# A change to a kernel

A Trainium2 kernel in raw Bass. Each change is traced through the code before it is run; then its result is given, and at the end why.

## The inputs

From the reference program:

~~~python
kernel_name = 'mk_flamingo_gated_d1_seqx_r4_7e499d'
~~~

The reference program's inputs, by name, type and shape:

~~~text
x: float32 [16, 128, 512]
ctx_2048: float32 [16, 128, 512]
g_xattn: float32 [1]
g_ffn: float32 [1]
L0_xattn_gamma: float32 []
L0_ffn_down_w: float32 [512, 256]
L0_ffn_down_b: float32 [256]
L0_ffn_up_w: float32 [256, 512]
L0_ffn_up_b: float32 [512]
L0_ffn_router_w: float32 [512, 8]
L0_ffn_router_b: float32 [8]
L0_ffn_shared_w1: float32 [256, 256]
L0_ffn_shared_b1: float32 [256]
L0_ffn_shared_w2: float32 [256, 256]
L0_ffn_shared_b2: float32 [256]
L0_ffn_core_w: float32 [512, 512]
L0_ffn_core_b: float32 [512]
L0_ffn_e0_w1: float32 [256, 256]
L0_ffn_e0_b1: float32 [256]
L0_ffn_e0_w2: float32 [256, 256]
L0_ffn_e0_b2: float32 [256]
L0_ffn_e1_w1: float32 [256, 512]
L0_ffn_e1_b1: float32 [512]
L0_ffn_e1_w2: float32 [512, 256]
L0_ffn_e1_b2: float32 [256]
L0_ffn_e2_w1: float32 [256, 768]
L0_ffn_e2_b1: float32 [768]
L0_ffn_e2_w2: float32 [768, 256]
L0_ffn_e2_b2: float32 [256]
L0_ffn_e3_w1: float32 [256, 1024]
L0_ffn_e3_b1: float32 [1024]
L0_ffn_e3_w2: float32 [1024, 256]
L0_ffn_e3_b2: float32 [256]
L0_ffn_e4_w1: float32 [256, 256]
L0_ffn_e4_b1: float32 [256]
L0_ffn_e4_w2: float32 [256, 256]
L0_ffn_e4_b2: float32 [256]
L0_ffn_e5_w1: float32 [256, 512]
L0_ffn_e5_b1: float32 [512]
L0_ffn_e5_w2: float32 [512, 256]
L0_ffn_e5_b2: float32 [256]
L0_ffn_e6_w1: float32 [256, 768]
L0_ffn_e6_b1: float32 [768]
L0_ffn_e6_w2: float32 [768, 256]
L0_ffn_e6_b2: float32 [256]
L0_ffn_e7_w1: float32 [256, 1024]
L0_ffn_e7_b1: float32 [1024]
L0_ffn_e7_w2: float32 [1024, 256]
L0_ffn_e7_b2: float32 [256]
~~~

## The kernel

This version passes the check below. Parts that the changes do not touch are left out, as marked.

~~~python
from contextlib import ExitStack
import numpy as np
import concourse.bass as bass
from concourse import mybir
F32 = mybir.dt.float32
F16 = mybir.dt.float16
U32 = mybir.dt.uint32
I32 = mybir.dt.int32
ALU = mybir.AluOpType
ACT = mybir.ActivationFunctionType
AX = mybir.AxisListType
P = 128
B, D, L = 16, 128, 512
NH, DH = 8, 16
QUADS = NH // 2
LB = L // P
# ... lines 17 to 19 left out
E = len(HID)
LAT = 256
# ... lines 22 to 39 left out
G4 = 4
NG = B // G4
BLK = 256
ROWS = B * D
REGION = ROWS + BLK
DUMP = E * REGION
HALVES = [1 if t <= 4 else 2 for t in TILES[:E]]
HBASE = [sum(HALVES[:e]) for e in range(E)]
NJ = (2 * ROWS // BLK + E - 1) * 2 - HALVES.count(1)
K2_LT, K2_ONE, K2_J, K2_H, K2_BASE, K2_PACK = 0, 64, 128, 192, 200, 208
# ... lines 50 to 52 left out
META = 16
ROW = 2 * LAT + 2 * META
class Tally:
    def __init__(self, sem, step=1):
        self.sem, self.step, self.value, self.at = sem, step, 0, {}
    def plan(self, *key, n=1):
        self.value += self.step * n
        self.at[key] = self.value
# ... lines 61 to 64 left out
    def wait(self, tally, *key, apart=False):
        if key not in tally.at:
            assert self.turn is None and key[0] < 0
            return
        v = tally.at[key]
        if self.turn is not None:
            later = (key[0] + self.period,) + key[1:]
            v = v + self.turn * (tally.at[later] - v)
            if apart or self.apart:
                v = self.eng.to_reg(v)
                self.eng.wait_ge(self.setup.sem, self.setup.value)
        self.eng.wait_ge(tally.sem, v)
# ... lines 77 to 107 left out
def constants():
# ... lines 109 to 123 left out
    low = np.arange(P)[:, None] < np.arange(P)[None, :]
# ... lines 125 to 134 left out
def program(nc, x, ctx_kv, gx, gf, gamma, wall, bcol, b2, rw, rb, upb, coreb, const, ones, out):
    x1s = nc.dram_tensor("x1_rows", [B, P, L], F32, kind="Internal").ap()
    us = nc.dram_tensor("u_rows", [B, P, L], F32, kind="Internal").ap()
    sq = nc.dram_tensor("q_scratch", [B, P, PARTS, L], F16, kind="Internal").ap()
    sk = nc.dram_tensor("k_scratch", [B, P, PARTS, L], F16, kind="Internal").ap()
# ... lines 140 to 143 left out
        sem = lambda n: whole.enter_context(nc.semaphore(n))
# ... lines 145 to 168 left out
def attention(nc, c, keep, sb, ps, sem, x, ctx_kv, gx, gf, gamma, wall, const, ones, x1s, us, sq, sk, sd):
    cst, whi, wlo, gate = keep["cst"], keep["whi"], keep["wlo"], keep["gate"]
    ident = cst[:, K_ID:K_ID + P]
    A = lambda n, s, d=F32: sb(n, s, d, c)
# ... lines 173 to 179 left out
        own = [A(f"{n}{i}", [P, 2, QUADS // 2, L], F16) for n in ("QS", "KS")]
# ... lines 181 to 186 left out
    QS, KS, VT = zip(*pair)
# ... lines 188 to 204 left out
    T = lambda n, step=1: Tally(sem(n), step)
# ... lines 206 to 214 left out
    t_max, t_dve, t_pool = T("dve_max"), T("dve_small"), T("pool")
    t_cst.plan("all")
    t_lead, t_lead_k = T("dve_lead"), T("act_lead")
    for what in ("veps", "qf", "qh", "ql"):
# ... lines 219 to 315 left out
    def sync(sp, tail):
        def stack(ck, b, g, side):
            scr, dst, stored = ((sq, QS[b % 2], t_sq), (sk, KS[b % 2], t_sk))[side]
            ck.wait(stored, b)
            ck.wait(t_ring, b - 2, "st", 4 * g + 3, 3)
            for a in range(2):
                src = scr[ck.index(b)].rearrange("(n a g d) r q -> g a (d r) n q", a=2, g=2, d=DH)[g, a]
                sp.dma_start(dst[HALF * a:HALF * a + K_QK, g, :, :], src).then_inc(t_stk[g][b % 2].sem, 16)
# ... lines 324 to 337 left out
        def load_weights(ck, n):
            ck.wait(t_pool, n - 2, "wlo")
            sp.dma_start(wst[n % 2], wall[:, bass.ds(ck.index(n) * WCH, WCH)]).then_inc(t_wl[n % 2].sem, 16)
        def body(ck, w):
            b, t, s = w + 1, w - 2, w - 3
            if w < 0:
                load_x(ck, 0)
                for dst, src in ((gate[:, 0:1], gx.partition_broadcast(P)),
                                 (gate[:, 1:2], gf.partition_broadcast(P))):
                    sp.dma_start(dst, src).then_inc(t_gates.sem, 16)
# ... lines 348 to 376 left out
            elif b < B:
                for side in (1, 0):
                    scr, hl, high, t_, last = ((sq, qhl, 0, t_sq, "ql"), (sk, khl, 1, t_sk, "kl"))[side]
                    ck.wait(t_pool, b, last)
# ... lines 381 to 422 left out
        over_windows(sp, body, tail, apart=True)
    def tensor(pe, tail):
# ... lines 425 to 429 left out
        def body(ck, w):
            if w < 0:
                return
            for kind, b, *rest in pe_jobs(w):
# ... lines 434 to 444 left out
                elif kind == "st":
                    s, j = rest
                    g, lb = s // 4, s % 4
# ... lines 448 to 456 left out
                elif kind == "pv":
                    s, half = rest
                    g, lb = s // 4, s % 4
# ... lines 460 to 478 left out
                else:
# ... lines 480 to 484 left out
                    for n in range(2):
                        lb = 2 * a + n
# ... lines 487 to 489 left out
    def scalar(act, tail):
        act.dma_start(ct[0], ctx_kv[0]).then_inc(t_c[0].sem, 16)
        act.wait_ge(t_c[0].sem, t_c[0].at[0,])
        act.copy(khl[0][:, 1, :], ct[0]).then_inc(t_lead_k.sem, 1)
# ... lines 494 to 507 left out
        def value_sums(ck, b, s):
            ck.wait(t_pv, b, s)
            ck.wait(t_pool, b - 1, "nb")
            ck.wait(t_ds, b - 1)
            act.copy(U[s // 4][:, :], pv[:, :]).then_inc(t_ev.sem, 1)
        def body(ck, w):
# ... lines 514 to 516 left out
            for kind, b, *rest in pe_jobs(w):
# ... lines 518 to 526 left out
                bank = ring[place[key] % 3]
                ck.wait(t_ring, *key)
                if kind == "st":
# ... lines 530 to 532 left out
                    act.activation(Pb[4 * (s % 2) + j][:, :], bank[:, :], ACT.Exp).then_inc(t_use.sem, 1)
# ... lines 534 to 539 left out
                elif kind == "m":
                    g, = rest
                    ck.wait(t_m[g], b - 1)
                    act.mul(mrow[g][:, :], bank[0:16, 0:P], -1.0).then_inc(t_use.sem, 1)
# ... lines 544 to 610 left out
    def gpsimd(pool, tail):
        pool.memset(minus_half[:, :], -0.5).then_inc(t_vt.sem, 1)
        def job(ck, b, what):
# ... lines 614 to 623 left out
            elif what == "num":
                ck.wait(t_pool, b, "nb")
# ... lines 626 to 738 left out
    def free_sums(eng):
        eng.wait_ge(t_pool.sem, t_pool.at[B - 1, "nb"])
# ... lines 741 to 751 left out
def ffn(nc, c, keep, sb, ps, sem, ends, x1s, us, bcol, b2, rw, rb, upb, coreb, const, out):
    cst, whi, wlo, gate = keep["cst"], keep["whi"], keep["wlo"], keep["gate"]
    ident = cst[:, K_ID:K_ID + P]
    A = lambda n, s, d=F32: sb(n, s, d, c)
    X, XA, u = keep["X"], keep["XA"], keep["u"]
    gsc = nc.dram_tensor("g_rows", [DUMP + BLK, ROW // 2], F32, kind="Internal").ap()
    ysum = nc.dram_tensor("y_sums", [2 * (ROWS + BLK), LAT], F32, kind="Internal").ap()
    by_token = ysum.rearrange("(t p s) c -> p t s c", p=P, s=2)
    xbs = nc.dram_tensor("xb_rows", [B, P, L], F32, kind="Internal").ap()
    uh, ul = A("uh", [P, LB, L], F16), A("ul", [P, LB, L], F16)
    bc, b2s, rws, rbb, tb, lp, gb, zs, Z = (keep[n] for n in ("bc", "b2s", "rws", "rbb", "tb", "lp", "gb", "zs", "Z"))
    uf = A("uf", [P, LB, L])
    gbs = u[:, :, :].rearrange("p t q -> p (t q)").bitcast(F16)
    gbh, gbl = (gbs[:, k * NT * 32:(k + 1) * NT * 32].rearrange("p (n c) -> p n c", c=32) for k in range(2))
    gf_, gh, gl = A("gf", [P, 2, L]), A("gh", [P, 2, L], F16), A("gl", [P, 2, L], F16)
    lg, pe_, pp, t8, t8i = A("lg", [P, G4, E]), A("pexp", [P, G4, E]), A("pp", [P, G4, E]), A("top", [P, G4, 8]), A("topi", [P, G4, 8], U32)
    red = A("red", [P, 8, G4])
    ef, m1, m2 = A("ef", [P, 2, G4]), A("m1", [P, G4, E]), A("m2", [P, G4, E])
    Gp, ident16 = A("Gp", [P, G4, 32 * STACK]), A("id16", [P, P], F16)[:, :]
    ms, csum, carry = A("msum", [P, G4, E], F16), A("csum", [P, E]), A("carry", [P, NG + 1, E], F16)
    cs2, tabs, GT = A("cst2", [P, NCONST2]), A("tabs", [P, 8 * sum(HALVES)]), [A(f"GT{i}", [32 * STACK, L], F16) for i in range(2)]
    Zs = Z[:, :].bitcast(F16)[0:32 * STACK, 0:LAT]
    lower, everyone = (cs2[:, n:n + P // 2].bitcast(F16) for n in (K2_LT, K2_ONE))
    rk, pk, slf = A("rk", [P, G4, E]), A("pk", [P, 2, G4, E]), A("slf", [P, 2, G4])
    Ga, Gb = pk[:, 0], pk[:, 1]
    slots, gat = A("slots", [P, NG, 2, G4], U32), A("gat", [P, 2, G4])
    nf, nz, ni, nb = A("nf", [P, E]), A("nz", [P, E], I32), A("ni", [P, E], I32), A("nb", [P, E], I32)
# ... lines 779 to 781 left out
    meta = [A(f"meta{i}", [P, 2, META]) for i in range(4)]
# ... lines 783 to 788 left out
    sah = [b2s[:, :].bitcast(F16), A("sah1", [P, L], F16)[:, :]]
    sal = [A(f"sal{i}", [P, L], F16)[:, :] for i in range(2)]
    rows = [A(f"rows{i}", [P, ROW // 2])[:, :].bitcast(F16) for i in range(2)]
    guh, gul = A("guh", [P, LB, L], F16), A("gul", [P, LB, L], F16)
    XB = A("XB", [P, G4, L])
    ysb = [A(f"ysb{i}", [P, 2, LAT]) for i in range(2)]
    acc = A("acc", [P, B, LAT])
# ... lines 796 to 806 left out
    lane = lambda n: acc[:, 2 * (n % 8):2 * (n % 8) + 2, :]
    blank = flat(u)[:, 0:ROW].rearrange("p (a c) -> p a c", a=2)
    xl = [uf[:, k, :] for k in range(LB)] + [gf_[:, 0, :], gf_[:, 1, :], flat(gh).bitcast(F32), flat(gl).bitcast(F32)]
    xl += [XA[:, k, :] for k in range(G4)]
    oh, ol = ([flat(v)[:, i * 1024:(i + 1) * 1024].rearrange("p (k q) -> p k q", k=2) for i in range(2)] for v in (uh, ul))
    Y = [ps(f"Y{i}", [P, G4, LAT], c) for i in range(2)]
    EH = [ps(f"EH{i}", [P, 2, L], c) for i in range(2)]
    H = [EH[i // 2][:, i % 2, :] for i in range(4)]
    N = [Y[i // 2][:, 2 * (i % 2):2 * (i % 2) + 2, :].rearrange("p t q -> p (t q)") for i in range(4)]
    RT = [Y[1][:, 2 * i:2 * i + 2, :].rearrange("p t q -> p (t q)").bitcast(F16) for i in range(2)]
    EY = [Y[1][:, 2 * i:2 * i + 2, :] for i in range(2)]
    T = lambda n, step=1: Tally(sem(n), step)
# ... lines 819 to 824 left out
    t_pe, t_act, t_dve, t_pool = T("f_pe"), T("f_act"), T("f_dve"), T("f_pool")
# ... lines 826 to 828 left out
    t_zr = T("zero_rows", 16)
    t_gt = [T(f"block_in{i}", 16) for i in range(4)]
    t_mt = [T(f"meta_in{i}", 16) for i in range(4)]
    t_ad = [T(f"y_added{i}", 16) for i in range(2)]
    t_as, t_dz = T("sums_out", 16), T("dump_zero", 16)
    t_dz.plan("all", n=B + 2)
    t_al = [T(f"sums_in{n}", 16) for n in range(8)]
    t_xl = [T(f"xb_in{i}", 16) for i in range(12)]
    t_o = T("f_out", 16)
    R_ = lambda names: [("r", n) for n in names]
    route_a = [f"max{t}" for t in range(G4)] + [f"idx{t}" for t in range(G4)] + ["ef", "m1", "m2", "ms", "cs", "ca"]
    route_p = ["psum", "prcp", "q2", "p2s", "dz"]
    route_b = ["rk", "p1", "p2", "sl", "su"]
    route_c = ["g1", "g2", "G1", "G2", "Gi", "G"]
    route_t = ["pn", "pr", "pq"]
    tables = ["nf", "nz", "ni", "nb", "H", "c1", "c2", "c3", "ex", "dx", "A", "M1", "r1", "M2", "r2", "pki", "D", "valid",
              "e", "h", "t", "f", "b", "sub", "ro0", "ro1", "ro2", "ro", "wo0", "wo", "bo0", "bo"]
    four = lambda name: [(name, k) for k in range(4)]
    def seq(engine, r):
        cur = lambda ops: [(r, *o) for o in ops if r < NG]
        old = lambda ops: [(r - 1, *o) for o in ops if r > 0]
        if r == 0:
            return [(0, *o) for o in {
                "pe": four("uT") + [("lg", 0), ("lt", 0), ("h", 0), ("h", 1), ("rk", 0)] + four("rt") + [("gt", 0)],
                "act": [("pexp", 1), ("e2", 0), ("h", 0), ("h", 1)] + four("gu") + four("guh") + four("row") + [("gt", 0)],
                "dve": four("uf") + [("lpc", 0)] + four("ul") + R_(["lred", "lb", "lmx", "lsub", "lcl"] + route_a + route_p) +
                       [("gl", 0), ("gl", 1)] + R_(route_c) + four("meta") + R_(route_b) + [("gul", 0), ("gul", 1), ("gtl", 0), ("gul", 2), ("gul", 3)],
                "pool": four("uhp") + [("gh", 0), ("gh", 1)] + four("sc"),
            }[engine]]
        last = r == NG - 1
        older = lambda ops: [(r - 2, *o) for o in ops if r > 1]
        if engine == "pe":
            ahead = cur(four("uT")) + older([("y", 1)]) + old([("a", 0), ("a", 1)]) + \
                cur([("lg", 0), ("lt", 0), ("h", 0), ("h", 1), ("rk", 0)] + ([("tot", 0)] if last else [])) + \
                (old([("y", 0)]) + cur(four("rt")) + old([("core", 0)]) if last else old([("y", 0), ("core", 0)]) + cur(four("rt"))) + \
                cur([("gt", 0)]) + old([("core", 1), ("core", 2)])
            if last:
                return ahead + old([("y", 1)]) + cur([("a", 0), ("a", 1)]) + old([("core", 3)]) + cur([("y", 0), ("y", 1)])
            return ahead + old([("core", 3)])
        if engine == "act":
            ahead = cur([(n, k) for k in range(LB) for n in ("uT", "uh")]) + old([("a", 0), ("sah", 0)]) + cur([("lg", 0)]) + \
                old([("a", 1), ("sah", 1)]) + older([("acc", 0), ("acc", 1)]) + cur([("pexp", 1), ("h", 0), ("gh", 0), ("h", 1), ("gh", 1), ("e2", 0)]) + \
                cur(four("row") + [("gt", 0)] + four("gu"))
            if last:
                return ahead + old([("acc", 0), ("acc", 1)]) + cur([("a", 0), ("sah", 0), ("a", 1), ("sah", 1)] + four("guh") + [("acc", 0), ("acc", 1)])
            return ahead + cur(four("guh"))
        if engine == "dve":
            low = lambda i: cur([("gl", i)]) if r == 1 else []
            ahead = cur(four("ul")) + old([("sal", 0)]) + cur(R_(["lred", "lb", "lmx", "lsub", "lcl"] + route_a)) + low(0) + \
                cur(R_(route_t + route_p)) + low(1) + cur(R_(route_b)) + (cur(R_(tables[:2])) if last else []) + \
                cur(R_(route_c) + four("meta")) + old([("sal", 1), ("core", 0)]) + cur([("gtl", 0)]) + old([("core", 1)]) + \
                (cur(R_(tables[2:])) if last else []) + old([("core", 2)])
            return ahead + (cur([("sal", 0), ("sal", 1)]) if last else []) + old([("core", 3)]) + cur(four("gul"))
        return cur(([("gl", 0), ("gl", 1)] if r > 1 else []) + four("sc"))
    ENGINES = (("pe", t_pe), ("act", t_act), ("dve", t_dve), ("pool", t_pool))
    BODIES = range(NG)
    for name, tally in ENGINES:
        for o in [o for r in BODIES for o in seq(name, r)]:
            if o[1] != "sc":
                tally.plan(*o)
    for r in range(NG):
        t_xx[r % 2].plan(r)
        t_uu[r % 2].plan(r)
        for t in range(G4):
            scattered(r, t).plan(r, t, n=2)
        if r < NG - 1:
            t_xs.plan(r, n=G4)
    early = {(0, "uT", k): k for k in range(LB)}
    early |= {(0, "lg", 0): 0, (0, "lt", 0): 1, (0, "h", 0): 2, (0, "h", 1): 3}
    moved = {(t_act, (0, "lg", 0)): (t_dve, (0, "lpc", 0))}
    for o in [(r, *o) for r in range(NG) for o in (("sah", 0), ("sah", 1), ("pexp", 1), ("e2", 0))]:
        moved[t_pool, o] = t_act, o
    for o in [(r, "gh", k) for r in range(1, NG) for k in range(2)]:
        moved[t_pool, o] = t_act, o
    for o in [(r, "gl", k) for r in range(2, NG) for k in range(2)]:
        moved[t_dve, o] = t_pool, o
    for k in range(LB):
        moved[t_act, (0, "uT", k)] = t_dve, (0, "uf", k)
        moved[t_act, (0, "uh", k)] = t_pool, (0, "uhp", k)
    ring = []
    for o in [o for r in BODIES for o in seq("pe", r) if o not in early]:
        if o[1] in ("uT", "lg", "lt", "h", "a", "gt", "core", "rk", "tot"):
            ring.append(o)
    place = {o: n for n, o in enumerate(ring)}
    bank = lambda *o: N[early[o]] if o in early else H[place[o] % 4]
    t_ah, t_sum = T("f_high"), T("f_sum")
    for j in range(NJ):
# ... lines 916 to 924 left out
    t_dve.plan("E", NJ - 1, "y")
    for j in range(NJ + 1):
        if j < NJ:
# ... lines 928 to 932 left out
    for j in range(NJ):
# ... lines 934 to 937 left out
    C_ORDER = list(range(12, 16)) + list(range(12))
    FIN, TURN = "fin", "ot"
    C_STEPS = [(TURN, 0), (TURN, 1)]
    for n in range(B):
        C_STEPS += [(FIN, n)] + ([(TURN, n + 2)] if n + 2 < B else [])
    for i in range(G4):
        t_pe.plan(NG - 1, "core", i)
        t_dve.plan(NG - 1, "core", i)
    sum_of = lambda n: t_sum if n < G4 else t_pool
# ... lines 947 to 953 stand in the diff
        else:
            t_dve.plan("C", n, FIN)
            t_o.plan("C", n)
    token = lambda n: Y[n % 4 // 2][:, 2 * (n % 2), :].rearrange("p (k q) -> p k q", k=2)
    piece = lambda v, n: v[n // G4 % 2][:, :, n % G4 * P:(n % G4 + 1) * P]
    where = {t: (xl[n], n) for n, t in enumerate(C_ORDER[4:])}
    for n, t in enumerate(C_ORDER[4:]):
        t_xl[n].plan(t)
    def summands(n):
        one, two = (lane(n)[:, k, :] for k in range(2))
        return one, one, two
    t_z, t_zd, t_zp = T("f_z"), T("f_zd"), T("f_zp")
    def wait(eng, tally, *key):
        tally, key = moved.get((tally, key), (tally, key))
        if key in tally.at:
            eng.wait_ge(tally.sem, tally.at[key])
        else:
            assert key[0] in (-1, NG) or key[0] == "C" and key[1] < 0, key
    def sync(sp):
# ... lines 973 to 1000 left out
        def spare_zeros():
            for lane_ in range(2):
                sp.dma_start(by_token[:, B:B + 2, lane_, :], zrow.unsqueeze(1).broadcast_to([P, 2, LAT])).then_inc(t_dz.sem, 16)
        def zeros_out(ck, w):
            sp.dma_start(by_token[:, ck.index(w), 1, :], zrow).then_inc(t_dz.sem, 16)
        def tables_in():
            for dst, src in ((b2s[:, :], b2), (rws[:, :, :], rw), (tb[:, :], upb.partition_broadcast(P)),
                             (lp[:, :], coreb.partition_broadcast(P)),
                             (rbb[:, :, :], rb.unsqueeze(0).broadcast_to([G4, E]).partition_broadcast(P))):
                sp.dma_start(dst, src).then_inc(t_in.sem, 16)
        def rest():
            last_x1, last_u = ends["late"]["sync"]
            load_u(2)
            last_u()
            last_x1()
            load_u(3)
            def sums(r):
                wait(sp, t_act, r, "acc", 1)
                sp.dma_start(by_token[:, G4 * r:G4 * r + G4, 0, :], acc[:, G4 * r:G4 * r + G4, :]).then_inc(t_as.sem, 16)
            blocks = lambda d: d.rearrange("(a p) c -> p a c", p=P)
            def fillers():
# ... lines 1022 to 1028 stand in the diff
            for r in range(NG - 1):
                if 1 <= r < NG - 2:
                    load_x(r + 1)
                if r == NG - 2:
                    sp.wait_ge(t_zd.sem, 10)
                    sp.dma_start(blocks(gsc[DUMP:DUMP + BLK, :]), blank).then_inc(t_zr.sem, 16)
                for t in range(G4):
                    if r == 0 and t == 1:
# ... lines 1037 to 1046 left out
            def all_rows_out():
# ... lines 1048 to 1051 left out
                sp.wait_ge(t_zr.sem, 16 * (E + 1))
            place_of = lambda j: sp.value_load(ro[0:1, j:j + 1], min_val=0, max_val=DUMP)
            def load(j, at):
                if j >= 4:
                    wait(sp, t_pe, "E", j - 4, "h", 1)
                sp.dma_start_transpose(gT[j % 4], gsc[bass.ds(at, BLK), 0:LAT].bitcast(F16)).then_inc(t_gt[j % 4].sem, 16)
# ... lines 1058 to 1060 left out
                sp.dma_start(meta[j % 4][:, :, :], blocks(gsc[bass.ds(at, BLK), LAT:LAT + META])).then_inc(t_mt[j % 4].sem, 16)
# ... lines 1062 to 1073 left out
            xloads = C_ORDER[4:12]
            for j in range(NJ - 3):
                load(j + 3, place_of(j + 3))
                if j == 4:
                    load_x(NG - 1)
                if j >= 3 and j % 3 == 0 and xloads:
                    t = xloads.pop(0)
# ... lines 1081 to 1092 stand in the diff
            for n, t in enumerate(C_ORDER):
                wait(sp, t_dve, "C", n, FIN)
                sp.dma_start(out[t], XB[:, t - 12, :] if t >= 12 else where[t][0]).then_inc(t_o.sem, 16)
                if n + 8 < B:
                    load_sums(n + 8)
            sp.wait_ge(t_o.sem, t_o.value)
        return {"zeros": zeros_out, "spare zeros": spare_zeros, "column table": column_in, "tables": tables_in, (B - 1, "column"): in_15, (B, "loads"): in_16, B + 1: before_17}, rest
    def tensor(pe):
        def three(dst, wc, mh, ml, first, last, swap=False, skip=False):
            for n, (a, b) in enumerate(((whi, mh), (wlo, mh), (whi, ml))):
                l, r = (b, a[:, wc]) if swap else (a[:, wc], b)
                m = pe.matmul(dst, l, r, start=first and n == 0, stop=last and n == 2, skip_group_check=skip)
            return m
        def bias_products(lo, hi):
            for n in range(lo, hi, 4):
                for k, (g_, w_, q) in enumerate((g_, w_, q) for g_, w_ in ((gbh, whi), (gbl, whi), (gbh, wlo)) for q in range(4)):
                    wc = slice(C_W2 + (n + q) * LAT, C_W2 + (n + q + 1) * LAT)
                    m = pe.matmul(Y[0][32 * q:32 * q + 32, 0, :], g_[:, n + q, :], w_[:, wc],
                                  start=(n == 0 and k < 4), stop=(n == NT - 4 and k >= 8))
            return m
        def bank_free(o):
            if place[o] >= 4:
                read_out(*ring[place[o] - 4])
        def read_out(q, name, i):
            if True:
                if name == "lt":
                    wait(pe, t_dve, q, "r", "lred")
                elif name == "core":
                    wait(pe, t_dve, q, "core", i)
                elif name in ("rk", "tot"):
                    wait(pe, t_dve, q, "r", "rk" if name == "rk" else "nf")
                elif name == "uT":
                    wait(pe, t_act, q, "uh", i)
                elif name == "gt":
                    wait(pe, t_dve, q, "gtl", 0)
                else:
                    wait(pe, t_act, q, name, i)
        def do(r, name, i):
            if (r, name, i) in place:
                bank_free((r, name, i))
                dst = bank(r, name, i)
            elif (r, name, i) in early:
                dst = bank(r, name, i)
                if name != "uT":
                    wait(pe, t_act, 0, "uT", early[0, name, i])
            if name == "uT":
                if i == 0:
                    wait(pe, t_uu[r % 2], r)
                for t in range(G4):
                    m = pe.transpose(dst[:, t * P:t * P + P], ub[r][:, t, i * P:i * P + P], ident)
            elif name == "lg":
                for k in range(LB):
                    wait(pe, t_act, r, "uT", k)
                    m = pe.matmul(dst[32 * k:32 * k + 32, :], rws[:, k, :], uf[:, k, :], start=True, stop=True)
            elif name == "lt":
                wait(pe, t_act, r, "lg", 0)
                for t in range(G4):
                    m = pe.transpose(dst[:, t * P:t * P + P], lp[:, t * P:t * P + P], ident)
            elif name == "h":
                for k in range(LB):
                    if i == 0:
                        wait(pe, t_act, r, "uh", k)
                        wait(pe, t_dve, r, "ul", k)
# ... lines 1156 to 1159 left out
            elif name == "a":
                if i == 0:
                    for k in range(2):
                        wait(pe, t_pool, r, "gh", k)
                        wait(pe, t_dve, r, "gl", k)
                for k in range(2):
                    c0 = C_W1 + (FIRST[E] + i) * LAT + k * P
                    m = three(dst, slice(c0, c0 + P), gh[:, k, :], gl[:, k, :], k == 0, k == 1)
            elif name == "rt":
                for k in range(2 if i == 0 else 0):
                    wait(pe, t_pool, r, "gh", k)
                    wait(pe, t_dve, r, "gl", k)
# ... lines 1172 to 1175 left out
                for n, g_ in enumerate((gh, gl)):
# ... lines 1177 to 1179 left out
            elif name == "rk":
                wait(pe, t_dve, r, "r", "ms")
                pe.matmul(dst[:, 0:G4 * E], lower, ms[:, :, :].rearrange("p t e -> p (t e)"), start=True, stop=False, skip_group_check=True)
                for t in range(G4 - 1):
                    m = pe.matmul(dst[:, (t + 1) * E:G4 * E].rearrange("p (t e) -> p t e", e=E), everyone,
                                  ms[:, t, :].unsqueeze(1).broadcast_to([P, G4 - 1 - t, E]),
                                  start=False, stop=False, skip_group_check=True)
                m = pe.matmul(dst[:, 0:G4 * E].rearrange("p (t e) -> p t e", e=E), everyone,
                              carry[:, r, :].unsqueeze(1).broadcast_to([P, G4, E]), start=False, stop=True, skip_group_check=True)
            elif name == "tot":
                wait(pe, t_dve, r, "r", "ca")
                m = pe.matmul(dst[:, 0:E], everyone, carry[:, NG, :], start=True, stop=True)
            elif name == "gt":
                wait(pe, t_dve, r, "r", "G")
                for t in range(G4):
                    m = pe.transpose(dst[0:32 * STACK, t * P:t * P + P], Gp[:, t, :], ident)
            elif name == "y":
                if i == 0:
                    if r == 0:
                        pe.wait_ge(t_z.sem, 8)
                    wait(pe, t_act, r - 1, "acc", 1)
                else:
                    wait(pe, t_dve, r, "gtl", 0)
                wait(pe, t_pool, r, "sah", i)
                wait(pe, t_dve, r, "sal", i)
                for t in range(G4):
                    dst = Y[0][:, t, :]
                    c0 = C_W2 + (FIRST[E] + i) * LAT
                    cols = slice(t * P, t * P + P)
                    m = three(dst, slice(c0, c0 + LAT), sah[i][:, cols], sal[i][:, cols], i == 0 and t % 2 == 0, False, swap=True, skip=True)
                    if i == 1:
                        m = pe.matmul(dst, GT[r % 2][:, t * P:t * P + P], Zs, start=False, stop=True, skip_group_check=True)
            elif name == "core":
                m = core(r, i, dst)
            m.then_inc(t_pe.sem, 1)
        def core(r, i, dst):
            for k in range(LB):
# ... lines 1217 to 1220 left out
                m = three(dst, slice(c0, c0 + L), guh[:, k, cols], gul[:, k, cols], k == 0, k == LB - 1, swap=True)
            return m
        def hidden(j, v):
            wait(pe, t_gt[j % 4], j)
            g = gT[j % 4]
            for n in range(2):
# ... lines 1227 to 1231 left out
                for s in range(2):
                    tile = 2 * n + s
                    dst = EH[j % 2][:, n, s * BLK:(s + 1) * BLK]
# ... lines 1235 to 1263 left out
        def rest():
# ... lines 1265 to 1268 left out
            for o in seq("pe", 0):
# ... lines 1270 to 1274 left out
                if o[1:] == ("gt", 0):
                    pe.wait_ge(t_z.sem, 5)
                    wait(pe, t_dve, 0, "r", "lred")
# ... lines 1278 to 1292 left out
            for n in range(2):
                wait(pe, t_act, "E", NJ - 1, n)
                wait(pe, t_act, "E", NJ - 2, n)
            for i in range(G4):
                core(NG - 1, i, H[i]).then_inc(t_pe.sem, 1)
            for kind, n in C_STEPS:
                if kind == TURN:
                    wait(pe, sum_of(n), "C", n, "sum")
                    wait(pe, t_dve, "C", n - 4, "ol")
                    if n in (2, 3):
                        wait(pe, t_dve, "E", NJ - 4 + n, "y")
                    for k in range(2):
                        m = pe.transpose(token(n)[:, k, :], lane(n)[:, 0, k * P:(k + 1) * P], ident)
                else:
                    wait(pe, t_dve, "C", n, "ol")
                    if n < G4:
                        wait(pe, t_dve, NG - 1, "core", n)
                    wait(pe, t_dve, "C", n - G4, FIN)
# ... lines 1311 to 1317 left out
    def scalar(act):
        def do(r, name, i):
# ... lines 1320 to 1329 left out
            elif name == "lg":
                wait(act, t_pe, r - 1, "lt", 0)
                m = act.copy(lp[:, :], src)
            elif name == "h":
                wait(act, t_pool, r - 1, "gh", i)
                wait(act, t_dve, r - 1, "gl", i)
                m = act.activation(gf_[:, i, :], src, ACT.Gelu, bias=bc[:, NTS + i:NTS + i + 1])
            elif name == "a":
                wait(act, t_pool, r - 1, "sah", i)
                wait(act, t_dve, r - 1, "sal", i)
                b_ = FIRST[E] + i
                m = act.activation(sa[i], src, ACT.Gelu, bias=bc[:, b_:b_ + 1])
            elif name == "gu":
                wait(act, t_dve, r, "ul", i)
                wait(act, t_pe, r, "lg", 0)
                wait(act, t_act, r, "uT", i)
                m = act.activation(uf[:, i, :], uf[:, i, :], ACT.Gelu)
            elif name == "guh":
                wait(act, t_act, r, "gu", i)
                wait(act, t_pe, r - 1, "core", G4 - 1)
                m = act.copy(guh[:, i, :], uf[:, i, :])
            elif name == "row":
                wait(act, t_pe, r, "rt", i)
                if r != 1 or i < 2:
                    wait(act, t_sc[i], r - 1, i)
                if r == 1 and i == 2:
                    ends["last"](act)
                m = act.copy(row_of(r, i)[:, 0:2 * LAT], RT[i % 2][:, 0:2 * LAT])
            elif name == "pexp":
                wait(act, t_dve, r, "r", "lcl")
                if r:
                    m = act.activation(pe_[:, :, :], lg[:, :, :], ACT.Tanh, scale=0.5)
                else:
                    m = act.activation(pe_[:, :, :], lg[:, :, :], ACT.Exp)
            elif name == "e2":
                wait(act, t_dve, r, "r", "dz")
                m = act.activation(red[:, 4, :], red[:, 3, :], ACT.Tanh, scale=0.5)
            elif name == "gh":
                wait(act, t_act, r, "h", i)
                wait(act, t_pe, r - 1, "rt", G4 - 1)
                m = act.copy(gh[:, i, :], gf_[:, i, :])
            elif name == "sah":
                wait(act, t_act, r, "a", i)
                wait(act, t_pe, r - 1, "y", i)
                if r == 0 and i == 0:
                    act.wait_ge(t_z.sem, 6)
                m = act.mul(sah[i], sa[i], 0.1)
            elif name == "gt":
                if r >= 2:
                    wait(act, t_pe, r - 2, "y", 1)
                m = act.copy(GT[r % 2][:, :], src[0:32 * STACK, :])
            elif name == "acc":
# ... lines 1382 to 1387 left out
                m = act.copy(acc[:, G4 * r + 2 * i:G4 * r + 2 * i + 2, :], Y[0][:, 2 * i:2 * i + 2, :])
            m.then_inc(t_act.sem, 1)
        def columns(j):
            v = act.value_load(bo[0:1, j:j + 1], min_val=0, max_val=8 * (sum(HALVES) - 1))
            if j >= 2:
                wait(act, t_act, "E", j - 2, 1)
            act.copy(bcur[:, j % 2, :], tabs[:, bass.ds(v, 8)]).then_inc(t_bc.sem, 1)
        def gates(j):
# ... lines 1396 to 1399 left out
            act.copy(gcur[:, j % 4, :].unsqueeze(2), meta[j % 4][:, :, bass.ds(v, 1)]).then_inc(t_gc.sem, 1)
        def rest():
            do(0, "e2", 0)
            ends["products"](act)
            for r in BODIES:
                for o in seq("act", r):
# ... lines 1406 to 1410 left out
                    if o == (0, "guh", 3):
                        act.wait_ge(t_z.sem, 4)
                        act.wait_ge(t_dz.sem, t_dz.value)
                        act.copy(zs[:, :], Y[0][:, 0, :]).then_inc(t_z.sem, 1)
                    elif o == (0, "row", 3):
                        act.wait_ge(t_z.sem, 6)
                        act.copy(Zs, Y[0][0:32 * STACK, 2, :]).then_inc(t_z.sem, 1)
# ... lines 1418 to 1421 left out
            for j in range(NJ):
                for n in range(2):
# ... lines 1424 to 1436 left out
                    act.copy(ah[j % 2][:, 2 * n:2 * n + 2, :], af[j % 2][:, 2 * n:2 * n + 2, :]).then_inc(t_ah.sem, 1)
# ... lines 1438 to 1441 left out
            for n in range(B):
                wait(act, t_pe, "C", n, TURN)
                wait(act, t_pe, "C", n - 8, FIN)
                act.copy(piece(oh, n), token(n)).then_inc(t_act.sem, 1)
# ... lines 1446 to 1452 left out
    def vector(dve):
# ... lines 1454 to 1459 left out
        k2 = lambda n: cs2[:, n:n + E]
        def route(r, what):
# ... lines 1462 to 1489 left out
            if what == "pn":
                wait(dve, t_pool, r, "pexp", 1)
# ... lines 1492 to 1498 left out
            if what == "psum":
                if r:
                    own("pq")
                else:
                    wait(dve, t_pool, r, "pexp", 1)
# ... lines 1504 to 1519 left out
            if what == "ms":
                own("m2")
                wait(dve, t_pe, r - 1, "rk", 0)
# ... lines 1523 to 1529 left out
            if what == "rk":
                wait(dve, t_pe, r, "rk", 0)
                return dve.tensor_tensor(rk[:, :, :], bank(r, "rk", 0)[:, 0:G4 * E].rearrange("p (t e) -> p t e", e=E),
                                         k2(K2_BASE).unsqueeze(1).broadcast_to([P, G4, E]), ALU.add)
            if what in ("p1", "p2"):
# ... lines 1535 to 1538 left out
                return dve.tensor_tensor(pk[:, n, :, :], rk[:, :, :], (m1, m2)[n][:, :, :], ALU.mult)
# ... lines 1540 to 1545 left out
            if what == "g1":
                wait(dve, t_pool, r, "e2", 0)
# ... lines 1548 to 1550 left out
            if what in ("G1", "G2"):
# ... lines 1552 to 1555 left out
                return dve.tensor_tensor((Ga, Gb)[n], (m1, m2)[n][:, :, :], wide(gat[:, n, :]), ALU.mult)
            if what == "Gi":
                wait(dve, t_pe, r - 1, "gt", 0)
                wait(dve, t_dve, r - 1, "meta", G4 - 1)
                return dve.tensor_copy(Gp[:, :, META - 1], cs2[:, K2_ID + G4 * r:K2_ID + G4 * r + G4])
            if what == "G":
                own("G2")
                wait(dve, t_pe, r - 1, "gt", 0)
                wait(dve, t_dve, r - 1, "meta", G4 - 1)
                ga, gb_ = (v.unsqueeze(2).broadcast_to([P, G4, STACK, E]) for v in (Ga, Gb))
                return dve.tensor_tensor(copies[:, :, :, 0:E], ga, gb_, ALU.add)
            if what == "nf":
                wait(dve, t_pe, r, "tot", 0)
                return dve.tensor_copy(nf[:, :], bank(r, "tot", 0)[:, 0:E])
            if what == "nz":
                own("nf")
                return dve.tensor_tensor(nz[:, :], nf[:, :], k2(K2_BASE), ALU.add)
            if what == "ni":
                own("nf")
                return dve.tensor_scalar(ni[:, :], nf[:, :], float(BLK - 1), None, ALU.add)
            if what == "nb":
                own("ni")
                return dve.tensor_scalar(nb[:, :], ni[:, :], 8, None, ALU.logical_shift_right)
            if what == "H":
                own("nb")
                return dve.tensor_tensor(hc[:, 0, 8:16], nb[:, :], k2(K2_H), ALU.mult)
            if what in ("c1", "c2", "c3"):
                n = int(what[1])
                own(("H", "c1", "c2")[n - 1])
                d = 1 << (n - 1)
                return dve.tensor_tensor(hc[:, n, 8:16], hc[:, n - 1, 8:16], hc[:, n - 1, 8 - d:16 - d], ALU.add)
            if what == "ex":
                own("c3")
                return dve.tensor_tensor(csum[:, :], hc[:, 3, 8:16], hc[:, 0, 8:16], ALU.subtract)
            if what == "A":
                own("ex")
                wait(dve, t_pe, NG - 1, "h", 1)
                return dve.tensor_tensor(wide_, jota.unsqueeze(2).broadcast_to([P, NJ, E]), per_j(csum[:, :]), ALU.is_ge)
            if what == "M1":
                own("A")
                return dve.tensor_tensor(wide2, wide_, per_j(k2(K2_PACK)), ALU.mult)
            if what == "r1":
                own("M1")
                return dve.tensor_reduce(tr[:, 0, :], wide2, AX.X, ALU.add)
            if what == "M2":
                own("r1")
                return dve.tensor_tensor(wide2, wide_, per_j(hc[:, 0, 7:15]), ALU.mult)
            if what == "r2":
# ... lines 1604 to 1664 left out
        def do(r, name, i):
# ... lines 1666 to 1677 left out
            elif name == "gl":
                wait(dve, t_act, r, "h", i)
                wait(dve, t_pool, r, "gh", i)
# ... lines 1681 to 1684 left out
            elif name == "sal":
                wait(dve, t_pool, r, "sah", i)
                m = dve.scalar_tensor_tensor(out=sal[i], in0=sa[i], scalar=0.1, in1=sah[i],
                                             op0=ALU.mult, op1=ALU.subtract)
            elif name == "gtl":
                wait(dve, t_act, r, "gt", 0)
                low = GT[r % 2][32:64, :]
# ... lines 1692 to 1700 left out
            elif name == "core":
                wait(dve, t_pe, r, "core", i)
# ... lines 1703 to 1722 left out
        def set_up():
# ... lines 1724 to 1736 left out
            dve.memset(carry[:, 0, :], 0.0).then_inc(t_zd.sem, 1)
# ... lines 1738 to 1746 left out
        def rest():
# ... lines 1748 to 1751 left out
            for r in BODIES:
                if r == NG - 1:
                    wait(dve, t_pe, 2, "uT", LB - 1)
                    dve.memset(blank, 0.0).then_inc(t_zd.sem, 1)
                    dve.wait_ge(t_zd.sem, 9)
                    dve.tensor_copy(blank[:, :, LAT + META - 1], cs2[:, K2_DUMP:K2_DUMP + 2]).then_inc(t_zd.sem, 1)
# ... lines 1758 to 1778 left out
            def token_sum(n):
                wait(dve, t_al[n % 8], "C", n)
                dve.tensor_tensor(*summands(n), ALU.add).then_inc(t_sum.sem, 1)
            token_sum(0)
            for kind, n in C_STEPS:
                if kind == TURN:
                    if n + 1 < G4:
                        token_sum(n + 1)
                    wait(dve, t_act, "C", n, "oh")
# ... lines 1788 to 1790 left out
                wait(dve, t_pe, "C", n, FIN)
                dst = XB[:, t - 12, :] if t >= 12 else where[t][0]
# ... lines 1793 to 1796 left out
        def collect(j):
# ... lines 1798 to 1800 left out
            dve.tensor_scalar(to[:, j % 2, :], meta[j % 4][:, :, META - 1], float(j % 2), None, ALU.add).then_inc(t_to.sem, 1)
# ... lines 1802 to 1806 left out
    def gpsimd(pool):
        cast = lambda dst, src, by=1.0: pool.tensor_scalar(dst, src, by, 1.0, ALU.mult, ALU.mult)
        def do(r, name, i):
            if name == "sc":
                wait(pool, t_dve, r, "meta", i)
# ... lines 1812 to 1817 left out
            if name == "uhp":
                wait(pool, t_dve, 0, "uf", i)
# ... lines 1820 to 1823 left out
            elif name == "gl":
                wait(pool, t_act, r, "h", i)
                wait(pool, t_act, r, "gh", i)
# ... lines 1827 to 1845 left out
        def rest():
# ... lines 1847 to 1868 left out
            for n in range(G4, B):
                wait(pool, t_al[n % 8], "C", n)
# ... lines 1871 to 1892 left out
~~~

## The check

Each version is built for the chip and then run in the instruction-level simulator with its race detector on. The run must end, and the outputs must be finite and agree with the reference within bounds. A version can fail by a data race, a semaphore race, a deadlock, NaN or inf, wrong values, a read of memory that it has not written, or a refusal by the build. The simulator fills memory that was never written with NaN and refuses most reads of bytes that still belong to an earlier tile. The race detector takes semaphore waits and drains, with what follows from them, as order. Queue order serves between TensorE's matmuls and transposes, except in the row-tile case below; on another engine it does not order a compute instruction's write after an earlier compute instruction's read, whatever the distance. It also counts as data races, when nothing orders them, two engines on one PSUM bank and 32-partition quadrant, reads included; two matmuls from different row tiles of one tiling mode into one bank and quadrant; and two Pool instructions in which different Q7 cores both read or both write the same 16 partitions, the cores being counted from each operand's start partition. A wait on an engine's compute instruction covers its earlier compute instructions. Most reads of SBUF or PSUM bytes last written under another tensor's name are refused, padding included.

## Change 1, to the kernel above

~~~diff
--- before.py
+++ after.py
@@ -947,7 +947,7 @@
     for kind, n in C_STEPS:
         t_pe.plan("C", n, kind)
         if kind == TURN:
-            t_al[n % 8].plan("C", n)
+            t_al[n % 8].plan("C", n, n=2 if n < G4 else 1)
             sum_of(n).plan("C", n, "sum")
             t_act.plan("C", n, "oh")
             t_dve.plan("C", n, "ol")
@@ -1022,7 +1022,7 @@
                 wait(sp, t_dve, NG - 1, "r", "nz")
                 for e in range(E):
                     v = sp.value_load(nz[0:1, e:e + 1], min_val=e * REGION, max_val=e * REGION + ROWS)
-                    sp.dma_start(blocks(gsc[bass.ds(v, BLK), :]), blank).then_inc(t_zr.sem, 16)
+                    sp.dma_start(blocks(gsc[bass.ds(v, BLK), LAT:LAT + META]), blank[:, :, LAT:LAT + META]).then_inc(t_zr.sem, 16)
             def store_x(r, t):
                 wait(sp, t_dve, r, "core", t)
                 sp.dma_start(xbs[r * G4 + t], xb[r][:, t, :]).then_inc(t_xs.sem, 16)
@@ -1081,12 +1081,14 @@
                     sp.dma_start(where[t][0], xbs[t]).then_inc(t_xl[where[t][1]].sem, 16)
             assert not xloads
             wait(sp, t_pe, "E", NJ - 1, "h", 1)
-            for s in range(2):
+            for s in ((NJ - 2) % 2, (NJ - 1) % 2):
                 sp.wait_ge(t_ad[s].sem, t_ad[s].value)
+                for n in range(G4):
+                    sp.dma_start(lane(n)[:, s, :], by_token[:, C_ORDER[n], s, :]).then_inc(t_al[n].sem, 16)
             def load_sums(n):
                 wait(sp, t_pe, "C", n - 8, TURN)
                 sp.dma_start(lane(n), by_token[:, C_ORDER[n], :, :]).then_inc(t_al[n % 8].sem, 16)
-            for n in range(8):
+            for n in range(G4, 8):
                 load_sums(n)
             for t in C_ORDER[12:]:
                 sp.dma_start(where[t][0], xbs[t]).then_inc(t_xl[where[t][1]].sem, 16)
~~~

### Trace

1. Hunks, in diff order.
 - Plan: `t_al[n % 8].plan("C", n, n=2 if n < G4 else 1)` doubles the planned increments for steps 0 to 3.
 - `fillers()`: each of the E DMAs writes only `gsc[v:v+BLK, LAT:LAT+META]` from `blank[:, :, LAT:LAT + META]`. The row is ROW//2 = (512+32)/2 = 272 words, so columns 256 to 271 are written and 0 to 255 are dropped.
 - Tail of `rest()` in sync: after each `t_ad[s]` wait, four half-lane loads from `by_token[:, C_ORDER[n], s, :]` into `lane(n)[:, s, :]`.
 - `load_sums` now starts at n = 4.

2. Semaphore values of `t_al`. For n = 0 the plan gives 32, and the two half loads post 16 each, so `wait(dve, t_al[n % 8], "C", n)` with 32 needs both in full. Step 8 shares the semaphore: its plan value is 32+16 = 48. `load_sums(8)` first runs `wait(sp, t_pe, "C", 0, TURN)`. That turn follows sum 0, which followed the 32, so nothing can fill an earlier wait. For n = 4 the value is 16 and step 12 gives 32. The counts agree. Two DMAs share a semaphore in flight, but no wait uses the intermediate 16, so the Trainium skill's warning about sharing does no harm.

3. Do the half loads read lanes that are still being added to? `dve.tensor_scalar(to[:, j % 2, :], meta..., float(j % 2), None, ALU.add)` makes block j's target row end in s = j % 2, and `t_ad` has two semaphores. With s = (NJ-2)%2 first, the wait at `t_ad[s].value` covers every add of that parity if adds are counted by j % 2; the lines that post `t_ad` are left out. The other parity touches odd or even rows of `ysum` only, so the bytes are disjoint. The second round follows both waits.

4. Is `acc` free when lanes 0 to 3, `acc[:, 0:8]`, are overwritten? `sums(r)` reads `acc` by DMA and posts `t_as`; adds into lane 0 need those sums landed, but the line that waits on `t_as` is left out. The half loads follow `wait(sp, t_pe, "E", NJ - 1, "h", 1)` and at least one `t_ad` total, as the full loads did with both. No printed line shows a failure here. Shapes are [128, 256] on both sides and legal.

5. Now the filler rows. Who writes payload columns 0 to 255 of `gsc` rows after an expert's last token? `nz = nf + K2_BASE` is the expert's count plus its base, so v is the first free row of region e. `gsc` is a fresh `kind="Internal"` tensor. Its printed writers are the fillers and `blocks(gsc[DUMP:DUMP + BLK, :])`, which remains full width but covers only the dump block. The `sc` jobs scatter one row per token and choice, to ranks below the count; their bodies are left out, but rows come from `row_of`, and there are exactly as many as tokens routed.

6. Who reads them? `sp.dma_start_transpose(gT[j % 4], gsc[bass.ds(at, BLK), 0:LAT].bitcast(F16))` takes whole 256-row blocks. The number of blocks is the count rounded up: `ni = nf + BLK-1`, then a shift right by 8. Take an expert with 500 tokens: two blocks, rows 0 to 511 of the region. Rows 500 to 511 have columns 256 to 271 from the filler and columns 0 to 255 from nobody. A first block of 256 rows is full; the last one is ragged.

7. Can a count avoid this? ROWS*2 = 4096 choices over eight experts would all have to be multiples of 256. With routing drawn from data that is not to be expected. Surplus block numbers j go to DUMP, which is written in full, so those stay clean.

8. What follows from the read? Were the load let through, the columns of `gT` for those rows would be NaN, `hidden` would stream them through matmul and Gelu, and gate 0 from `meta` would not cancel NaN. Matmul columns keep tokens apart, and the target in `META - 1` is the dump row of `ysum`, outside the rows `by_token` loads for C_ORDER. So real outputs could stay finite, yet the read of unwritten memory itself is a failure of the check.

9. Weighing: the split loads hold on the printed lines; their only open parts rest on unseen lines. The narrowed filler is met much earlier, at the first ragged block's transpose load, on any schedule. The forecast is a read of never-written `gsc` payload, with NaN along the way as the nearest alternative description.

Verdict before the run: it reads memory that it has not written, or goes out of bounds (chance of passing: 8 in 100).

### Result

The version produced NaN or inf.

~~~text
NonfiniteError: g_rows has 19968 nan elements, 15.234375%
~~~

## Why change 1 failed

Another version passed the same check. Against the failing version (the hunks that bear on the fault; 8 others are left out):

~~~diff
--- before.py
+++ after.py
@@ -1019,10 +1021,11 @@
                 sp.dma_start(by_token[:, G4 * r:G4 * r + G4, 0, :], acc[:, G4 * r:G4 * r + G4, :]).then_inc(t_as.sem, 16)
             blocks = lambda d: d.rearrange("(a p) c -> p a c", p=P)
             def fillers():
-                wait(sp, t_dve, NG - 1, "r", "nz")
+                wait(sp, t_act, NG - 1, "nz", 0)
                 for e in range(E):
-                    v = sp.value_load(nz[0:1, e:e + 1], min_val=e * REGION, max_val=e * REGION + ROWS)
-                    sp.dma_start(blocks(gsc[bass.ds(v, BLK), LAT:LAT + META]), blank[:, :, LAT:LAT + META]).then_inc(t_zr.sem, 16)
+                    v = sp.value_load(nz[0:1, e:e + 1], min_val=0, max_val=ROWS)
+                    region = gsc[e * REGION:(e + 1) * REGION, :]
+                    sp.dma_start(blocks(region[bass.ds(v, BLK), :]), blank).then_inc(t_zr.sem, 16)
             def store_x(r, t):
                 wait(sp, t_dve, r, "core", t)
                 sp.dma_start(xbs[r * G4 + t], xb[r][:, t, :]).then_inc(t_xs.sem, 16)
~~~

`gsc` is the DRAM tensor named "g_rows". The change narrows each filler store to `gsc[bass.ds(v, BLK), LAT:LAT + META]`, columns 256 to 271. Past an expert's last token, columns 0 to 255 then have no printed writer. The dump block is still stored in full and token rows come from the scatters.

The loader still takes whole blocks: `gsc[bass.ds(at, BLK), 0:LAT].bitcast(F16)`, which is 256 rows by 512 halves, 131072 elements. The message's 19968 is 15.234375% of exactly that, and 19968 / 512 = 39 whole rows. So the refused access is very likely this transpose load, on a last block holding 217 token rows and 39 padding rows. The simulator's NaN fill, a rule of the check, decides the case.

The repair stores `blank` over all 272 columns again, through `region[bass.ds(v, BLK), :]`. That writes the missing bytes and is a cure; moving the region offset out of `nz` is not needed for it.

On a chip the padding would hold whatever HBM held. Its target word in `META - 1` is still written, so its sums likely go to dump rows, but the lines and constants that would prove this are left out. Harm there is unclear, and not run.

The trace in hindsight. The forecast had the right cause but the wrong kind of failure: step 9 says "The forecast is a read of never-written `gsc` payload", while the run reported NaN in `g_rows`, which that step kept as "the nearest alternative description". Steps 5 and 6 decided it: the payload columns without a writer, and the loader that takes 256 whole rows. Step 7's inference that counts would be ragged is confirmed by the 39 rows. Recounted, 272 words per row, columns 256 to 271, 4096 choices, and semaphore values 32, 48 and 16 all hold. Steps 3 and 4 rested on left-out lines: those that post `t_ad` and the one that waits on `t_as`. The printed hunk does not show whether the passing version keeps the split loads of `t_al`, so those doubts stay open here. Step 8's dump-row claim rests on left-out lines.

To carry over. When a padding store is narrowed to the columns that carry meaning, check every later load of those rows at its full width: here a whole-block transpose load still read the dropped payload, which the simulator fills with NaN.
